# Hybrid block: normalised linear attention, multi-head attention and top-2 expert routing

A Trainium2 kernel in raw Bass, and a series of changes to it. Each change is traced through the code, then its result is given.

The kernel takes 16 images through a group-normalised linear attention, a layer-normalised eight-head attention and a mixture of eight experts with two per token. Each engine runs its own program over the images, offset in time by `t`, and semaphores order the engines and the DMAs. Queries and keys are split into three bf16 parts, stored by `sp` to `scr`, and loaded back stacked into `qst` and `kst`, rings of three slots, so that one matmul sums six part products. `max_scores` on `pe` computes the scores whose row maxima `row_max` on `dve` takes; their negated parts come back through `mrow` as three further rows of `qst`, which `exp_scores` multiplies with rows of ones in `kst`. Routed rows are scattered into `slots` in DRAM, and the experts then run on 39 tiles of 256 rows.

## The inputs

The reference program's inputs, by name, type and shape:

~~~text
x: float32 [16, 128, 16, 16]
L0_conv_Wq: float32 [16, 128]
L0_conv_bq: float32 [16]
L0_conv_Wk: float32 [16, 128]
L0_conv_bk: float32 [16]
L0_conv_Wv: float32 [128, 128]
L0_conv_bv: float32 [128]
L0_conv_gamma: float32 [1]
L1_attn_Wq: float32 [128, 128]
L1_attn_Wk: float32 [128, 128]
L1_attn_Wv: float32 [128, 128]
L1_attn_Wo: float32 [128, 128]
L1_ffn_router_w: float32 [128, 8]
L1_ffn_router_b: float32 [8]
L1_ffn_w1: float32 [8, 128, 256]
L1_ffn_b1: float32 [8, 256]
L1_ffn_wg: float32 [8, 256, 256]
L1_ffn_bg: float32 [8, 256]
L1_ffn_wv: float32 [8, 256, 256]
L1_ffn_bv: float32 [8, 256]
L1_ffn_w2: float32 [8, 256, 128]
L1_ffn_b2: float32 [8, 128]
~~~

## The kernel

This version passes the check below. Parts that the changes do not touch are left out, as marked.

~~~python
from contextlib import ExitStack
import concourse.bass as bass
import numpy as np
from concourse import mybir
F32 = mybir.dt.float32
F32R = mybir.dt.float32r
BF16 = mybir.dt.bfloat16
U32 = mybir.dt.uint32
I32 = mybir.dt.int32
ALU = mybir.AluOpType
ACT = mybir.ActivationFunctionType
AX = mybir.AxisListType
B = 16
C = 128
N = 256
P = 128
TPB = N // P
NT = B * TPB
TOK = B * N
KD = 16
H = 8
HD = 16
E = 8
TOP = 2
FF = 256
GN_EPS = 1e-5
LN_EPS = 1e-5
SCALE = 0.25
RING = 3
STACK = 6 * HD
QROWS = STACK + 3
LOADS = 5
PART = 32
ROW = C + 2
PAIR = 2 * P
SLOTS = TOK + PAIR
MAXT = TOK // PAIR
ST = 39
assert ST >= (TOP * TOK + E * (PAIR - 1)) // PAIR
LANES = 12
WORDS = -(-ST // 8)
ROUTE = 22
GN = ((0, 1), (1, 4), (4, 8), (8, B))
RAMP = 4
LAST_GROUP = RAMP + 1
EXPERT_AT = {2: 2, 3: 3, 4: 6, 5: 9, 6: 12, 7: 16}
SPARE = ST - TOP * TOK // PAIR
PADS = E + SPARE
FIRST_COLS = (("gavg", P), ("ident", P), ("wkv", C + KD), ("wq", KD), ("bkv", C + KD), ("bq", 1), ("gamma", 1))
LATER_COLS = (("lower", P), ("awq", C), ("awk", C), ("awv", C), ("awo", 2 * C), ("rw", E), ("rb", E),
              ("target", 2 * NT), ("prefer", E), ("first_slot", E), ("step", MAXT), ("upto", E * E),
              ("tile_no", ST), ("powers", 8))
N_FIRST = sum(n for _, n in FIRST_COLS)
N_COLS = N_FIRST + sum(n for _, n in LATER_COLS)
def need(eng, sem, items, per=1, cap=None):
    v = items * per
    if isinstance(v, int):
        if cap is not None:
            v = min(v, cap * per)
        if v <= 0:
            return
    eng.wait_ge(sem, v)
def done(eng, sem, images, per=1, extra=0):
    v = images * per + extra
    if isinstance(v, int):
        v = min(v, B * per)
        if v <= 0:
            return
    eng.wait_ge(sem, v)
def waits_after(eng, met, waits, most=None):
# ... lines 71 to 83 left out
def done_after(eng, met, *waits):
    waits_after(eng, met, waits, B)
def need_after(eng, met, *waits):
    waits_after(eng, met, waits)
def part(t, a):
    return t[:, a:6 - a:5 - 2 * a, :]
def halves(t):
    return t[:].rearrange("p (a n) -> p a n", a=2)
def live(b):
    return not isinstance(b, int) or 0 <= b < B
def within(j):
    return not isinstance(j, int) or 0 <= j < ST
def pick(t, i, n=1):
    return t[:, bass.ds(i, n), :].rearrange("p a n -> p (a n)")
def front(b):
    return RAMP <= b < B
def steps(eng, step, last, first=RAMP - 1):
    for t in range(first, last):
        step(t, t % 2)
def expert_words(eng, packed):
    return [eng.value_load(packed[0:1, g:g + 1], min_val=0, max_val=E ** 8 - 1) for g in range(WORDS)]
def expert_of(eng, words, j):
    return eng.snap((words[j // 8] // E ** (j % 8)) % E)
def constants():
    row = np.arange(P)
    pad = np.zeros((PADS + 1, PAIR, ROW), np.float32)
    pad.view(np.uint32)[PADS] = 0x3F803F80
    pad.view(np.uint32)[:PADS, :, C + 1] = TOP * TOK + np.arange(PADS * PAIR).reshape(PADS, PAIR)
    tok = NT * row[:, None, None] + np.arange(NT)[None, None, :] + TOK * np.arange(TOP)[None, :, None]
    tables = {
        "gavg": np.kron(np.eye(P // 4), np.full((4, 4), 0.25)), "ident": np.eye(P),
# ... lines 115 to 122 left out
def hybrid_block(nc, x, cols, w1_t, b1, wg, bg, wv, bv2, w2, b2, pad, out):
    ctx = ExitStack()
    with ctx:
        def sb(name, shape, dt=F32):
            return ctx.enter_context(nc.sbuf_tensor(name, shape, dt))
        def ps(name, shape, dt=F32):
            return ctx.enter_context(nc.psum_tensor(name, shape, dt))
        def sem(name):
            return ctx.enter_context(nc.semaphore(name))
        X = sb("X", [P, B, N])
        T = sb("T", [P, NT, C])
        A = sb("A", [P, E, 2 * FF])
# ... lines 135 to 217 left out
        table_b = sb("table_b", [P, ST], I32)
        qst = sb("qst", [P, RING, H * N], BF16)
        kst = sb("kst", [P, RING, H * N], BF16)
        vring = sb("vring", [P, RING, TPB * C])
        prob = sb("prob", [P, H, TPB, N])
        MX = [ps(f"MX{i}", [P, 2, N]) for i in range(2)]
        EX = [ps(f"EX{i}", [P, 2, N]) for i in range(2)]
        PV = ps("PV", [P, 2, N])
        W = [ps(f"W{i}", [P, 512]) for i in range(3)]
        scr = nc.dram_tensor("qk_parts", (B, 6, P, N), BF16, kind="Internal").ap()
        slots = nc.dram_tensor("slots", (E * SLOTS + SPARE * PAIR, ROW), F32, kind="Internal").ap()
        res = nc.dram_tensor("res", (TOP * TOK + PADS * PAIR, C), F32, kind="Internal").ap()
# ... lines 230 to 246 left out
        def pair_of_rows(t, flat):
            return t[:].rearrange(flat)[:, 0:2 * ROW].rearrange("p (k c) -> p k c", c=ROW)
        xt_more = sb("xt_more", [P, LANES - 6, 2, ROW])
        xt = ([pair_of_rows(t, "p k n -> p (k n)") for t in kvT] + [pair_of_rows(t, "p a r -> p (a r)") for t in oT]
# ... lines 251 to 258 left out
        gT = [gT_both[:, p] for p in range(2)]
        yb = [sb(f"yb{p}", [P, 2, C]) for p in range(2)]
        ys = [sb(f"ys{p}", [P, 2, C]) for p in range(4)]
        fold_w = [wgv[:], Ae_both[:], gT_both[:].rearrange("p q k n -> p q (k n)"),
                  xt_more[:].rearrange("p l k c -> p (l k c)")[:, 0:4 * FF].rearrange("p (k n) -> p k n", k=FF // P)]
        fold_w += [X[:, 4 * i:4 * i + 4, :].rearrange("p (k h) n -> p k (h n)", k=FF // P) for i in range(E - 4)]
        fold_1 = [w1s[:]] + [v[:] for v in ys] + [v[:] for v in yb] + [xT[0][:].rearrange("p (k c) -> p k c", c=C)]
        brow = [v[:] for v in rest]
        y0 = X[:].rearrange("p b n -> p (b n)").rearrange("p (t c) -> p t c", c=C)
        spare = prob[:].rearrange("p h k n -> p (h k n)")
        past = spare[:, 0:ST * E].rearrange("p (j e) -> p j e", e=E)
        pastn = spare[:, ST * E:2 * ST * E].rearrange("p (j e) -> p j e", e=E)
        cmp_ = spare[:, 2 * ST * E:2 * ST * E + E * MAXT].rearrange("p (e j) -> p e j", e=E)
        y1 = prob[:].rearrange("p h k n -> p (h k n)").rearrange("p (t c) -> p t c", c=C)
        banks = [t[:].rearrange("p a n -> p (a n)") for t in (*MX, *EX)] + [
            PV[:].rearrange("p a n -> p (a n)"), W[0][:], W[1][:], W[2][:]]
        gate_b = [t[:] for t in EX]
        val_b = [PV[:], W[0][:].rearrange("p (a n) -> p a n", a=2)]
        y_b = [W[1 + p][:, 0:2 * C].rearrange("p (k c) -> p k c", c=C) for p in range(2)]
        fin = [t[:].rearrange("p r n -> p (r n)").bitcast(F32)[:, 0:B // 2 * N].rearrange("p (b n) -> p b n", n=N)
               for t in (qst, kst)]
        names = """one_ld x_ld0 x_ld1 x_ld2 x_ld3 warm_ok f_ld c_ld z_pool z_dve g_bn g_ag g_sq g_m2 g_mm g_all g_sqm g_var
            g_eps g_rstd g_shift idb_ok xn_ok xs_ok kv_mm kv_ok q_mm q_ok vk_mm vk_ok out_mm x1_ok
            t1_mm T_ok bn1 agg1 nm1_ok ve1_ok rs1_ok nb1_ok tn1_ok t2_mm xnT_ok qk_mm hi_ok rest_ok
            mid_ok lo_ok v_mm v_ok vaug_ok parts_st stack_ld0 stack_ld1 mx_mm mx_ok mp0 mr0 mp1 mp2 mT_mm mT_ok
            mrow_ld ex_mm ex_ok pv_mm oT_ok rden_ok onrm_ok ao_ok wo_mm t2_ok bn2 agg2 nm2_ok ve2_ok
            rs2_ok nb2_ok tn2_ok t3_mm x2T_ok rt_mm lg_ok z_cum ones_ok w_ld fold_ld0 fold_ld1 fold_ld2 fold_ld3 fold_ld4 fold_ld5 fold_ld6 fold_ld7 bgv_ld bgvT_mm bgvT_ok
            fold_mm A_ok fbias_mm brow_ok browT_mm bias_ok route lexp_ok rank_mm copy_ok tag_ok gate_ok
            row_st0 row_st1 cend_ok cnt_mm cnt_ok tab tab_ok pad_st pad2_st slot_ld0 slot_ld1
            slot_ld2 slot_ld3 slot_ld4 slot_ld5 slot_ld6 slot_ld7 slot_ld8 slot_ld9 slot_ld10 slot_ld11 xT_mm xT_ok Ae_ok gate_mm val_mm sg_ok gT_ok
            y_mm yb_ok ys_ok b2_ld res_st0 res_st1 res_st2 res_st3 sum fin_mm fin_ok out_st
            y_ld0 y_ld1 y_ld2 y_ld3""".split()
        s = {n: sem(n) for n in names}
        def pad_slots(eng, experts, pad_ok):
            eng.wait_ge(s["cnt_ok"], 1)
            for e in experts:
                n_e = eng.value_load(cnt_i[0:1, e:e + 1], min_val=0, max_val=TOK)
                eng.dma_start(slots[bass.ds(n_e + e * SLOTS, PAIR), :], pad[e]).then_inc(s[pad_ok], 16)
        def rows_sent(eng, b, q):
            if not isinstance(b, int) or b >= 0:
                eng.wait_ge(s[f"row_st{q}"], TOP * TPB * ((b - q) * 8 + 16))
        block = ctx.enter_context(nc.Block())
        @block.sync
        def _(sp):
            def load_images(g):
                lo, hi = GN[g]
                sp.dma_start(X[:, lo:hi, :], x[lo:hi].rearrange("b c n -> c b n")).then_inc(s[f"x_ld{g}"], 16)
            def load_expert(e):
                if e >= 4:
                    sp.wait_ge(s["xn_ok"], 4 * (e - 3))
                    sp.wait_ge(s["xs_ok"], 4 * (e - 3))
                sp.dma_start(fold_1[e], w1_t[e].rearrange("(k f) d -> f k d", f=P)).then_inc(s[f"fold_ld{e}"], 16)
                for n, w in enumerate((wg, wv)):
                    sp.dma_start(fold_w[e][:, :, n * FF:(n + 1) * FF], w[e].rearrange("(k f) n -> f k n", f=P)
                                 ).then_inc(s[f"fold_ld{e}"], 16)
            for g in range(len(GN)):
                load_images(g)
            sp.dma_start(kst[STACK:QROWS, :, :].rearrange("p r n -> p (r n)").bitcast(F32),
                         pad[PADS].rearrange("p c -> (p c)")[0:(QROWS - STACK) * RING * H * N // 2].rearrange(
                             "(p n) -> p n", p=QROWS - STACK)).then_inc(s["one_ld"], 16)
            load_expert(0)
            load_expert(1)
            def step(t, p):
                b, q = t - 4, p
                if live(b):
                    ring = b % RING if isinstance(b, int) else sp.snap(b % RING)
                    done(sp, s["mT_ok"], b + 1)
                    sp.dma_start(qst[STACK:QROWS, ring, :].rearrange("a (r t) -> a r t", t=P), mrow[q][:]).then_inc(s["mrow_ld"], 16)
                b = t - 2
                if live(b):
                    ring = b % RING if isinstance(b, int) else sp.snap(b % RING)
                    done_after(sp, (s["x_ld0"], 16), (s["parts_st"], b + 1, 16),
                               (s["ex_mm"], b - RING + 1, H))
                    src = scr[b].rearrange("a (d h) t -> a d (h t)", h=H)
                    half = 4 * HD
                    def twice(v):
                        return v.rearrange("(o a) d n -> o (a d) n", o=1).broadcast_to([2, v.shape[0] * HD, H * N])
                    for dst, lo, hi, v in ((qst, 0, half, twice(src[0:2])), (qst, half, STACK, src[0:3:2]),
                                           (kst, 0, half // 2, twice(src[4:5])), (kst, half // 2, half, twice(src[5:6])),
                                           (kst, half, STACK, src[3:6:2])):
                        sp.dma_start(dst[lo:hi, ring, :], v).then_inc(s[f"stack_ld{b % 2}"], 16)
                b, q = t - 1, 1 - p
                if live(b):
                    done(sp, s["hi_ok"], b + 1)
                    done(sp, s["mid_ok"], b + 1)
                    done(sp, s["lo_ok"], b + 1)
                    sp.dma_start(scr[bass.ds(b, 1)].rearrange("o a p t -> (o p) a t"),
                                 parts[q][:]).then_inc(s["parts_st"], 16)
                for e, at in EXPERT_AT.items():
                    if t == at:
                        load_expert(e)
                if t == RAMP + 1:
                    sp.dma_start(b1c[:], b1.rearrange("e f k -> f e k")).then_inc(s["bgv_ld"], 16)
                    for n, v in enumerate((bg, bv2)):
                        sp.dma_start(bgvr[2 * E * n:2 * E * (n + 1), :], v.rearrange("e (k f) -> (e k) f", f=P)
                                     ).then_inc(s["bgv_ld"], 16)
                if t == RAMP + 4:
                    sp.dma_start(b2s[:], b2.partition_broadcast(P)).then_inc(s["b2_ld"], 16)
                if t == RAMP + 6:
                    sp.dma_start(slots[E * SLOTS:, :].rearrange("(a r) c -> a (r c)", a=P),
                                 pad[E:PADS].rearrange("t p c -> (t p) c").rearrange("(a r) c -> a (r c)", a=P)
                                 ).then_inc(s["pad_st"], 16)
                if t == RAMP:
                    sp.dma_start(w2s[:], w2.rearrange("e (k f) c -> f e k c", f=P)).then_inc(s["w_ld"], 16)
            steps(sp, step, B + 5, 0)
# ... lines 364 to 374 left out
            for j in range(ST):
# ... lines 376 to 378 left out
                first = sp.value_load(table_b[0:1, j:j + 1], min_val=0, max_val=E * SLOTS + (SPARE - 1) * PAIR)
                sp.dma_start(xt[j % LANES], slots[bass.ds(first, PAIR), :].rearrange("(p k) c -> p k c", k=2)
                             ).then_inc(s[f"slot_ld{j % LANES}"], 16)
            for lane in range(4):
# ... lines 383 to 397 left out
        def _(pool):
# ... lines 399 to 402 left out
            for p in range(2):
                pool.memset(vaug[p][:, :, :, HD:HD + 1], 1.0).then_inc(s["z_pool"], 1)
            def group_roots(lo, hi, again):
                pool.wait_ge(s["g_eps"], again + 1)
                pool.tensor_tensor(grstd[:, lo:hi], gvar[:, lo:hi], neg_half[:, lo:hi],
                                   ALU.pow).then_inc(s["g_rstd"], 1)
            group_roots(*GN[0], 0)
# ... lines 410 to 413 left out
            def scatter_rows(b, q, n):
                done_after(pool, met, (s["route"], b + 1, ROUTE), (s["copy_ok"], b + 1),
                           (s["tag_ok"], b + 1), (s["gate_ok"], b + 1))
                for k in range(TPB):
                    pool.indirect_dma_start(
                        out=slots, out_offset=bass.IndirectOffsetOnAxis(ap=dest[q][:, n, k:k + 1], axis=0),
                        in_=rows[q][:, n, k, :], in_offset=None).then_inc(s[f"row_st{q}"], 16)
            def lo_parts(b, q):
                done(pool, s["mid_ok"], b + 1)
                done(pool, s["parts_st"], b - 1, 16)
                pool.tensor_tensor(part(parts[q], 2), halves(rest[q]), part(parts[q], 1),
                                   ALU.subtract).then_inc(s["lo_ok"], 1)
            def root_of_t(b):
                root(b, b % 2, nm1, ve1, rs1, nb1, "nm1_ok", "ve1_ok", "rs1_ok", "nb1_ok", "tn1_ok")
            def step(t, p):
# ... lines 429 to 443 left out
                if live(b):
                    m = mneg[q][:].rearrange("p h k -> p (h k)")
                    done_after(pool, met, (s["mx_ok"], b + 1, H), (s["mT_mm"], b - 1))
                    pool.tensor_scalar(mparts[q][:, 0, :], m, 1.0, 0.0, ALU.mult, ALU.add).then_inc(s["mp0"], 1)
                    done(pool, s["mp0"], b + 1)
                    pool.tensor_tensor(mrest[q][:], m, mparts[q][:, 0, :], ALU.subtract).then_inc(s["mr0"], 1)
                    done_after(pool, met, (s["mr0"], b + 1))
                    pool.tensor_scalar(mparts[q][:, 1, :], mrest[q][:], 1.0, 0.0, ALU.mult,
                                       ALU.add).then_inc(s["mp1"], 1)
                    done(pool, s["mp1"], b + 1)
                    pool.tensor_tensor(mparts[q][:, 2, :], mrest[q][:], mparts[q][:, 1, :],
                                       ALU.subtract).then_inc(s["mp2"], 1)
                if t == LAST_GROUP:
                    group_roots(*GN[3], 3)
# ... lines 458 to 463 left out
            def root(b, q, nm, ve, rs, nb, nm_ok, ve_ok, rs_ok, nb_ok, used):
                done(pool, s[used], b - 1, TPB)
                done(pool, s[ve_ok], b + 1)
                pool.tensor_tensor(rs[q][:], ve[q][:], neg_half[:, 0:TPB], ALU.pow).then_inc(s[rs_ok], 1)
                done(pool, s[nm_ok], b + 1)
                done(pool, s[rs_ok], b + 1)
                pool.tensor_tensor(nb[q][:], nm[q][:], rs[q][:], ALU.mult).then_inc(s[nb_ok], 1)
# ... lines 471 to 486 left out
        def _(act):
# ... lines 488 to 490 left out
            def head_exp(b, h):
                done(act, s["ex_mm"], b, H, h + 1)
                done(act, s["pv_mm"], b - 1, 2, h // 4 + 1)
                act.activation(prob[:, h, :, :], EX[h % 2][:], ACT.Exp, scale=SCALE).then_inc(s["ex_ok"], 1)
            def norm_x(b, p):
                for g in range(len(GN)):
                    if b == GN[g][0]:
                        act.wait_ge(s["g_shift"], 2 * (g + 1))
                done(act, s["q_mm"], b - 1)
                act.activation(xn[p][:], pick(X, b), ACT.Identity, scale=grstd[:, bass.ds(b, 1)],
                               bias=gshift[:, bass.ds(b, 1)]).then_inc(s["xn_ok"], 1)
            def norm_plus_x(b, p):
                done(act, s["x1_ok"], b - 1)
                act.activation(xs[p][:], pick(X, b), ACT.Identity, scale=grstd1[:, bass.ds(b, 1)],
                               bias=gshift[:, bass.ds(b, 1)]).then_inc(s["xs_ok"], 1)
            def layer_norm(b, q, rs, nb, tn, nb_ok, tn_ok, used):
                done_after(act, (s["c_ld"], 16), (s[nb_ok], b + 1), (s[used], b - 1))
                for k in range(TPB):
                    act.activation(tn[:, k, :], pick(T, TPB * b + k), ACT.Identity, scale=rs[q][:, k:k + 1],
                                   bias=nb[q][:, k:k + 1]).then_inc(s[tn_ok], 1)
            def first_norm(b, q):
                layer_norm(b, q, rs1, nb1, tn1[q], "nb1_ok", "tn1_ok", "t2_mm")
            def normed_columns(b, q):
                done(act, s["t2_mm"], b + 1)
                done(act, s["v_mm"], b - 1)
                act.copy(xnT[q][:], W[0][:, 0:N]).then_inc(s["xnT_ok"], 1)
            def vk_columns(b, q):
                done(act, s["vk_mm"], b + 1)
                done(act, s["out_mm"], b - 1)
                act.activation(vkz[q][0:KD, :], W[1][0:KD, 0:C], ACT.Copy,
                               scale=gamma_c).then_inc(s["vk_ok"], 1)
            def query(b, q, bank):
                done(act, s["q_mm"], b + 1)
                act.activation(qz[q][0:KD, :], bank, ACT.Identity, bias=bq_c).then_inc(s["q_ok"], 1)
            def rows_of_t(b):
                done(act, s["t1_mm"], b + 1)
                act.copy(pick(T, TPB * b, TPB), W[2][:, 0:N]).then_inc(s["T_ok"], 1)
            def hi_parts(b, q):
                done(act, s["qk_mm"], b + 1)
                done(act, s["parts_st"], b - 1, 16)
                act.copy(part(parts[q], 0), halves(W[0])).then_inc(s["hi_ok"], 1)
            def mid_parts(b, q):
                done(act, s["rest_ok"], b + 1)
                act.copy(part(parts[q], 1), halves(rest[q])).then_inc(s["mid_ok"], 1)
            def values(b, bank):
                done(act, s["v_mm"], b + 1)
                done(act, s["vaug_ok"], b - RING + 1)
                act.copy(pick(vring, b % RING), bank).then_inc(s["v_ok"], 1)
            def folded(*experts):
                for e in experts:
                    act.wait_ge(s["fold_mm"], e + 1)
                    act.copy(pick(A, e), MX[e % 2][:].rearrange("p a n -> p (a n)")).then_inc(s["A_ok"], 1)
            def step(t, p):
# ... lines 544 to 571 left out
                if live(b):
                    done(act, s["tn2_ok"], b + 1, TPB)
                    act.copy(rows[q][:, 1, :, 0:C], rows[q][:, 0, :, 0:C]).then_inc(s["copy_ok"], 1)
                    act.copy(rows[q][:, :, :, C + 1].bitcast(U32), tgt[:, :, bass.ds(TPB * b, TPB)]).then_inc(s["tag_ok"], 1)
                if live(t - 1):
                    mid_parts(t - 1, o)
                b, q = t - 4, p
                if live(b):
                    done(act, s["v_ok"], b + 1)
                    done(act, s["pv_mm"], b - 1, 2)
                    act.copy(vaug[q][:, :, :, 0:HD].rearrange("p k h d -> p (k h) d"),
                             pick(vring, b % RING).rearrange("p (r d) -> p r d", d=HD)
                             ).then_inc(s["vaug_ok"], 1)
                if t == B + 3:
                    folded(0, 1)
# ... lines 587 to 591 left out
                    for k in range(TPB):
                        act.activation(lexp[q][:, k, :], lg[q][:, k, :], ACT.Exp,
                                       bias=lneg[q][:, k, :]).then_inc(s["lexp_ok"], 1)
                if e:
                    for h in range(3):
                        head_exp(t - 4, h)
                if front(t):
                    rows_of_t(t)
                if e:
                    head_exp(t - 4, 3)
                    head_exp(t - 4, 4)
                if e:
                    head_exp(t - 4, 5)
                if t >= RAMP and live(t + 1):
                    norm_x(t + 1, o)
                if e:
                    head_exp(t - 4, 6)
                if e:
                    head_exp(t - 4, 7)
                if t >= RAMP and live(t + 1):
                    norm_plus_x(t + 1, o)
                b, q = t - 3, o
                if live(b):
                    done(act, s["mT_mm"], b + 1)
                    done(act, s["mrow_ld"], b - 1, 16)
                    act.copy(mrow[q][:], W[2][0:3 * H * TPB, 0:P // 2].bitcast(BF16)).then_inc(s["mT_ok"], 1)
                if t == B + 4:
                    folded(4, 5)
                if t == B + 5:
                    folded(6, 7)
            act.wait_ge(s["f_ld"], 16)
            act.dma_start(cs[:, N_FIRST:], cols[:, N_FIRST:]).then_inc(s["c_ld"], 16)
            norm_x(0, 0)
            norm_plus_x(0, 0)
            spare_q, spare_v = EX[0][0:KD, 0, :], PV[:, 0, :]
            query(0, 0, spare_q)
            vk_columns(0, 0)
            rows_of_t(0)
            norm_x(1, 1)
            first_norm(0, 0)
            normed_columns(0, 0)
            query(1, 1, spare_q)
            vk_columns(1, 1)
            norm_plus_x(1, 1)
            hi_parts(0, 0)
            norm_x(2, 0)
            rows_of_t(1)
            mid_parts(0, 0)
            values(0, spare_v)
# ... lines 641 to 657 left out
            words = expert_words(act, packed)
            act.wait_ge(s["lo_ok"], B)
            act.wait_ge(s["fold_mm"], E)
            act.wait_ge(s["fbias_mm"], E)
            act.wait_ge(s["bias_ok"], 2)
            for j in range(-2, ST + 1):
# ... lines 664 to 669 left out
                if within(i):
# ... lines 671 to 673 left out
                    for k in range(2):
                        act.activation(sg[q][:, k, :], gate_b[q][:, k, :], ACT.Silu,
                                       bias=bias[:, bass.ds(e, 1), k:k + 1].rearrange("p o n -> p (o n)")
                                       ).then_inc(s["sg_ok"], 1)
                i, q = j - 1, (j - 1) % 2
# ... lines 679 to 689 left out
        def _(dve):
            for z in (qz[0], qz[1], vkz[0], vkz[1]):
                dve.memset(z[:], 0.0).then_inc(s["z_dve"], 1)
            for z in (cum[1], mask[1]):
                dve.memset(z[:], 0.0).then_inc(s["z_cum"], 1)
            def channel_stats(lo, hi):
                for b in range(lo, hi):
                    for g in range(len(GN)):
                        if b == GN[g][0]:
                            dve.wait_ge(s[f"x_ld{g}"], 16)
                    dve.bn_stats(gstat[:, b, :], X[:, b, :]).then_inc(s["g_bn"], 1)
            def channel_moments(lo, hi, again):
                dve.wait_ge(s["g_bn"], hi)
                for b in range(lo, hi):
                    dve.bn_aggr(gagg[:, b, :], gstat[:, b, :]).then_inc(s["g_ag"], 1)
                dve.wait_ge(s["g_ag"], hi)
                v = slice(lo, hi)
                dve.tensor_tensor(gtmp[:, v], gagg[:, v, 0], gagg[:, v, 0], ALU.mult).then_inc(s["g_sq"], 1)
                dve.wait_ge(s["g_sq"], again + 1)
                dve.tensor_tensor(gagg[:, v, 1], gagg[:, v, 1], gtmp[:, v], ALU.add).then_inc(s["g_m2"], 1)
            def group_variance(lo, hi, again, means=None):
                v = slice(lo, hi)
                if means is None:
# ... lines 713 to 720 left out
                dve.tensor_scalar(gvar[:, v], gvar[:, v], GN_EPS, None, ALU.add).then_inc(s["g_eps"], 1)
            def group_scales(lo, hi, again):
                v = slice(lo, hi)
                dve.wait_ge(s["g_rstd"], again + 1)
                dve.scalar_tensor_tensor(gshift[:, v], gall[:, v, 0], -1.0, grstd[:, v], ALU.mult,
                                         ALU.mult).then_inc(s["g_shift"], 1)
                dve.tensor_scalar(grstd1[:, v], grstd[:, v], 1.0, None, ALU.add).then_inc(s["g_shift"], 1)
# ... lines 728 to 734 left out
            def over(v, n):
                return v.broadcast_to([P, v.shape[1], n])
            def along(v, k):
                return v.rearrange("p (o n) -> p o n", o=1).broadcast_to([P, k, v.shape[1]])
            def router(b, q):
                n = [0]
                def did(ins):
                    n[0] += 1
                    ins.then_inc(s["route"], 1)
                def wait():
                    done(dve, s["route"], b, ROUTE, n[0])
# ... lines 746 to 802 left out
            def row_max(b, p, c):
                k, pair = c // 4, c % 4
                done(dve, s["mx_mm"], b, H, c + 1)
                if c == 0:
                    done(dve, s["mp2"], b - 1)
                dve.tensor_reduce(mneg[p][:, 2 * pair:2 * pair + 2, k], MX[c % 2][:], AX.X, ALU.max,
                                  negate=True).then_inc(s["mx_ok"], 1)
            def stats(b, q, st, ag, ve, nm, ready, bn, agg, ve_ok, nm_ok, used, route):
                done_after(dve, met, (s[ready], b + 1))
# ... lines 812 to 821 left out
            def key_values(b, q):
                done(dve, s["kv_mm"], b + 1)
                done(dve, s["vk_mm"], b - 1)
                dve.tensor_tensor(kvT[q][:], W[1][:, 0:TPB * (C + KD)].rearrange("p (k n) -> p k n", k=TPB),
                                  bkv_b.rearrange("p (o n) -> p o n", o=1).broadcast_to([P, TPB, C + KD]),
                                  ALU.add).then_inc(s["kv_ok"], 1)
            def first_sum(b, q):
                done(dve, s["out_mm"], b + 1)
                done(dve, s["xs_ok"], b + 1)
                done(dve, s["t1_mm"], b - 1)
                dve.tensor_tensor(x1[q][:], W[1][:, 0:N], xs[q][:], ALU.add).then_inc(s["x1_ok"], 1)
            def first_stats(b, q, route):
                stats(b, q, st1, ag1, ve1, nm1, "T_ok", "bn1", "agg1", "ve1_ok", "nm1_ok", "nb1_ok", route)
            def remainder(b, q):
                done(dve, s["hi_ok"], b + 1)
                done(dve, s["lo_ok"], b - 1)
                dve.tensor_tensor(halves(rest[q]), halves(W[0]), part(parts[q], 0),
                                  ALU.subtract).then_inc(s["rest_ok"], 1)
            def bias_rows(i):
                dve.wait_ge(s["lo_ok"], B)
                dve.wait_ge(s["fbias_mm"], 4 * i + 4)
                dve.tensor_copy(brow[i], EX[i][:].rearrange("p a n -> p (a n)")).then_inc(s["brow_ok"], 1)
            def bias_columns(i):
                dve.wait_ge(s["browT_mm"], i + 1)
                v = EX[i][:].rearrange("p a n -> p (a n)").rearrange("p (e m r) -> p e m r", e=E // 2, r=32)
                dve.tensor_tensor(bias[:, 4 * i:4 * i + 4, :].rearrange("p e (n k) -> p e n k", n=2),
                                  v[:, :, :, 0].rearrange("p e (n k) -> p e n k", n=2),
                                  bgv[:, 4 * i:4 * i + 4], ALU.add).then_inc(s["bias_ok"], 1)
            def step(t, p):
                o = 1 - p
                m = live(t - 3)
                def row_maxima(*cs):
                    if m:
                        for c in cs:
                            row_max(t - 3, o, c)
# ... lines 857 to 862 left out
                if live(b):
# ... lines 864 to 867 left out
                    done(dve, s["oT_ok"], b + 1)
                    dve.reciprocal(rden[q][:], oT[q][:, :, HD]).then_inc(s["rden_ok"], 1)
                if t == B + 3:
                    dve.wait_ge(s["bgvT_mm"], 1)
# ... lines 872 to 893 left out
                def maximum(c):
                    next(route, None)
                    row_maxima(c)
                    next(route, None)
# ... lines 898 to 958 left out
            def tab(ins):
                n_tab[0] += 1
                ins.then_inc(s["tab"], 1)
                dve.wait_ge(s["tab"], n_tab[0])
# ... lines 963 to 966 left out
            dve.tensor_copy(cnt_i[:], cnt[:]).then_inc(s["cnt_ok"], 1)
            tab(dve.tensor_tensor(cmp_, cnt[:].rearrange("p (e o) -> p e o", o=1).broadcast_to([P, E, MAXT]),
                                  along(slot_step, E), ALU.is_gt))
            tab(dve.tensor_reduce(tiles_e[:], cmp_, AX.X, ALU.add))
            tab(dve.tensor_tensor(upto[:], along(tiles_e[:], E), upto_c.rearrange("p (a b) -> p a b", a=E),
                                  ALU.mult))
            tab(dve.tensor_reduce(ends[:], upto[:], AX.X, ALU.add))
            tab(dve.tensor_tensor(past, tile_no.rearrange("p (j o) -> p j o", o=1).broadcast_to([P, ST, E]),
                                  along(ends[:], ST), ALU.is_ge))
            tab(dve.tensor_reduce(te[:], past, AX.X, ALU.add))
# ... lines 977 to 993 left out
            for j in range(-2, ST + 1):
# ... lines 995 to 999 left out
                if within(i):
# ... lines 1001 to 1003 left out
                    for k in range(2):
                        dve.wait_ge(s["sg_ok"], 2 * i + k + 1)
                        dve.scalar_tensor_tensor(gT[q][:, k, :], val_b[q][:, k, :],
                                                 bias[:, bass.ds(e, 1), 2 + k:3 + k].rearrange("p o n -> p (o n)"),
                                                 sg[q][:, k, :], ALU.add, ALU.mult).then_inc(s["gT_ok"], 1)
                i, q = j - 1, (j - 1) % 2
                if within(i):
                    e = expert_of(dve, words, i)
                    need(dve, s["ys_ok"], i - 1, 2)
                    dve.wait_ge(s["y_mm"], i + 1)
                    dve.tensor_tensor(yb[q][:], y_b[q], b2s[:, bass.ds(e, 1), :].broadcast_to([P, 2, C]),
                                      ALU.add).then_inc(s["yb_ok"], 1)
            for g in range(8):
                if g % 2 == 0:
                    dve.wait_ge(s[f"y_ld{g // 2}"], 32)
                v = slice(g * (NT // 8), (g + 1) * (NT // 8))
                dve.tensor_tensor(y0[:, v, :], y0[:, v, :], y1[:, v, :], ALU.add).then_inc(s["sum"], 1)
        @block.tensor
        def _(pe):
            def group_means(lo, hi, again, means=None):
                pe.wait_ge(s["g_m2"], again + 1)
                if means is None:
                    means = MX[0][:, 0, 2 * lo:2 * hi]
                pe.matmul(means, gavg, gagg[:, lo:hi, :].rearrange("p b k -> p (b k)"),
                          start=True, stop=True).then_inc(s["g_mm"], 1)
            pe.wait_ge(s["f_ld"], 16)
            group_means(*GN[0], 0)
            pe.wait_ge(s["z_dve"], 4)
            def stack(t, b, h, lo=0, n=N, rows=STACK):
                v = t[0:rows, bass.ds(b % RING, 1), h * N + lo:h * N + lo + n]
                return v.rearrange("p o n -> p (o n)")
            def max_scores(b, c):
                k, pair = c // 4, c % 4
                if c == 0:
                    pe.wait_ge(s[f"stack_ld{b % 2}"], 16 * LOADS * (b // 2 + 1))
                done(pe, s["mx_ok"], b, H, c - 1)
                if b == 0 and c == 0:
                    pe.wait_ge(s["g_all"], 3)
                for u in range(2):
                    h = 2 * pair + u
                    mm = pe.matmul(MX[c % 2][:, u, :], stack(qst, b, h, k * P, P), stack(kst, b, h),
                                   start=True, stop=True)
                mm.then_inc(s["mx_mm"], 1)
            def exp_scores(b, h):
                if h == 0:
                    done(pe, s["mrow_ld"], b + 1, 16)
                done(pe, s["ex_ok"], b, H, h - 1)
                for k in range(TPB):
                    mm = pe.matmul(EX[h % 2][:, k, :], stack(kst, b, h, k * P, P, QROWS),
                                   stack(qst, b, h, rows=QROWS), start=True, stop=True)
                mm.then_inc(s["ex_mm"], 1)
            def weigh(b, q, g):
                if g == 0:
                    done(pe, s["vaug_ok"], b + 1)
                    done(pe, s["oT_ok"], b)
                done(pe, s["ex_ok"], b, H, 4 * g + 4)
                for k in range(TPB):
                    for j in range(4):
                        mm = pe.matmul(PV[32 * j:32 * j + 32, g, :], vaug[q][:, k, 4 * g + j, :],
                                       prob[:, 4 * g + j, k, :], start=(k == 0), stop=(k == TPB - 1))
                mm.then_inc(s["pv_mm"], 1)
            def key_values(b, q):
                done(pe, s["xn_ok"], b + 1)
                done(pe, s["x1_ok"], b)
                for k in range(TPB):
                    mm = pe.matmul(W[1][:, k * (C + KD):(k + 1) * (C + KD)], xn[q][:, k * P:(k + 1) * P],
                                   wkv, start=True, stop=True)
                mm.then_inc(s["kv_mm"], 1)
            def query(b, q, bank):
                if b < RAMP:
                    done(pe, s["q_ok"], b)
                pe.matmul(bank, wq, xn[q][:], start=True, stop=True).then_inc(s["q_mm"], 1)
            def value_by_key(b, q):
                done(pe, s["kv_ok"], b + 1)
                for k in range(TPB):
                    mm = pe.matmul(W[1][0:KD, 0:C], kvT[q][:, k, C:C + KD], kvT[q][:, k, 0:C],
                                   start=(k == 0), stop=(k == TPB - 1))
                mm.then_inc(s["vk_mm"], 1)
            def conv_output(b, q):
                done(pe, s["vk_ok"], b + 1)
                done(pe, s["q_ok"], b + 1)
                pe.matmul(W[1][:, 0:N], vkz[q][:], qz[q][:], start=True, stop=True).then_inc(s["out_mm"], 1)
            def rows_of_t(b, q):
                done(pe, s["x1_ok"], b + 1)
                if b < RAMP:
                    done(pe, s["T_ok"], b)
                for k in range(TPB):
                    mm = pe.transpose(W[2][:, k * P:(k + 1) * P], x1[q][:, k * P:(k + 1) * P], ident)
                mm.then_inc(s["t1_mm"], 1)
            def normed_columns(b, q):
                done(pe, s["tn1_ok"], b + 1, TPB)
                for k in range(TPB):
                    mm = pe.transpose(W[0][:, k * P:(k + 1) * P], tn1[q][:, k, :], ident)
                mm.then_inc(s["t2_mm"], 1)
            def query_keys(b, q):
                done(pe, s["xnT_ok"], b + 1)
                pe.matmul(W[0][:, 0:N], awq, xnT[q][:], start=True, stop=True)
                pe.matmul(W[0][:, N:2 * N], awk, xnT[q][:], start=True, stop=True).then_inc(s["qk_mm"], 1)
            def values(b, q, bank):
                if b < RAMP:
                    done(pe, s["v_ok"], b)
                for k in range(TPB):
                    mm = pe.matmul(bank[:, k * C:(k + 1) * C], xnT[q][:, k * P:(k + 1) * P], awv,
                                   start=True, stop=True)
                mm.then_inc(s["v_mm"], 1)
            def fold(e, k):
                if k == 0:
                    pe.wait_ge(s[f"fold_ld{e}"], 48)
                    pe.wait_ge(s["mx_ok"], B * H)
                    need(pe, s["A_ok"], e - 1)
                    if e == 1:
                        pe.wait_ge(s["bgvT_ok"], 1)
                mm = pe.matmul(MX[e % 2][:].rearrange("p a n -> p (a n)"), fold_1[e][:, k, :], fold_w[e][:, k, :],
                               start=(k == 0), stop=(k == FF // P - 1))
                if k == FF // P - 1:
                    mm.then_inc(s["fold_mm"], 1)
            def fold_whole(*experts):
                for e in experts:
                    for k in range(FF // P):
                        fold(e, k)
            def fold_bias(*experts):
                for e in experts:
                    pe.wait_ge(s[f"fold_ld{e}"], 48)
                    pe.wait_ge(s["ex_ok"], B * H)
                    i, at = e // 4, e % 4 * P
                    for k in range(FF // P):
                        for n in range(4):
                            mm = pe.matmul(EX[i][32 * n:32 * n + 32].rearrange("p a n -> p (a n)")[:, at:at + P],
                                           b1c[:, e, k:k + 1].broadcast_to([P, 32]),
                                           fold_w[e][:, k, n * P:(n + 1) * P],
                                           start=(k == 0), stop=(k == FF // P - 1))
                    mm.then_inc(s["fbias_mm"], 1)
            def bias_to_columns(i):
                pe.wait_ge(s["brow_ok"], i + 1)
                for n in range(4):
                    mm = pe.transpose(EX[i][:].rearrange("p a n -> p (a n)")[:, n * P:(n + 1) * P],
                                      brow[i][:, n * P:(n + 1) * P], ident)
                mm.then_inc(s["browT_mm"], 1)
            def step(t, p):
                o = 1 - p
                def maxima(*cs):
                    if live(t - 3):
                        for c in cs:
                            max_scores(t - 3, c)
                def exps(*hs):
                    if live(t - 4):
                        for h in hs:
                            exp_scores(t - 4, h)
# ... lines 1152 to 1160 left out
                if live(b):
                    done_after(pe, (s["c_ld"], 16), (s["mp2"], b + 1), (s["T_ok"], t), (s["v_ok"], t - 1))
                    pe.transpose(W[2][0:3 * H * TPB, 0:P // 2].bitcast(BF16),
                                 mparts[q][:].rearrange("p a r -> p (a r)"), idb[:]).then_inc(s["mT_mm"], 1)
                b, q = t - 7, o
                if live(b):
# ... lines 1167 to 1193 left out
                if t == B + 3:
                    pe.wait_ge(s["bgv_ld"], 48)
                    pe.wait_ge(s["mx_ok"], B * H)
                    pe.transpose(MX[1][:, 0, 0:4 * E], bgvr[:], ident[0:4 * E, 0:4 * E]).then_inc(s["bgvT_mm"], 1)
                    fold_whole(0)
# ... lines 1199 to 1349 left out
def kernel(**inputs):
# ... lines 1351 to 1354 left out
    def by_head(w):
        return w.T.reshape(C, H, HD).transpose(0, 2, 1).reshape(C, C)
# ... lines 1357 to 1375 left out
    for name, v in arrays.items():
        arrays[name] = v = np.ascontiguousarray(v)
        aps[name] = nc.dram_tensor(f"in_{name}", v.shape, mybir.dt.from_np(v.dtype), kind="ExternalInput").ap()
    out = nc.dram_tensor("out_0_dram", (B, C, N), F32, kind="ExternalOutput").ap()
# ... lines 1380 to 1383 left out
~~~

## The check

Each version is built for the chip and then run in the instruction-level simulator with its race detector on. The run must end, and the outputs must be finite and agree with the reference within bounds. A version can fail by a data race (a PSUM bank conflict among them), a semaphore race, a deadlock, NaN or inf, wrong values, a read of memory that it has not written, or a refusal by the build. The simulator fills memory that was never written with NaN and refuses most reads of bytes that still belong to an earlier tile.

## Change 1, to the kernel above

~~~diff
--- before.py
+++ after.py
@@ -29,7 +29,7 @@
 RING = 3
 STACK = 6 * HD
 QROWS = STACK + 3
-LOADS = 5
+LOADS = 6
 PART = 32
 ROW = C + 2
 PAIR = 2 * P
@@ -280,7 +280,7 @@
         names = """one_ld x_ld0 x_ld1 x_ld2 x_ld3 warm_ok f_ld c_ld z_pool z_dve g_bn g_ag g_sq g_m2 g_mm g_all g_sqm g_var
             g_eps g_rstd g_shift idb_ok xn_ok xs_ok kv_mm kv_ok q_mm q_ok vk_mm vk_ok out_mm x1_ok
             t1_mm T_ok bn1 agg1 nm1_ok ve1_ok rs1_ok nb1_ok tn1_ok t2_mm xnT_ok qk_mm hi_ok rest_ok
-            mid_ok lo_ok v_mm v_ok vaug_ok parts_st stack_ld0 stack_ld1 mx_mm mx_ok mp0 mr0 mp1 mp2 mT_mm mT_ok
+            mid_ok lo_ok v_mm v_ok vaug_ok parts_st stack_ld mx_mm mx_ok mp0 mr0 mp1 mp2 mT_mm mT_ok
             mrow_ld ex_mm ex_ok pv_mm oT_ok rden_ok onrm_ok ao_ok wo_mm t2_ok bn2 agg2 nm2_ok ve2_ok
             rs2_ok nb2_ok tn2_ok t3_mm x2T_ok rt_mm lg_ok z_cum ones_ok w_ld fold_ld0 fold_ld1 fold_ld2 fold_ld3 fold_ld4 fold_ld5 fold_ld6 fold_ld7 bgv_ld bgvT_mm bgvT_ok
             fold_mm A_ok fbias_mm brow_ok browT_mm bias_ok route lexp_ok rank_mm copy_ok tag_ok gate_ok
@@ -323,20 +323,24 @@
                 if live(b):
                     ring = b % RING if isinstance(b, int) else sp.snap(b % RING)
                     done(sp, s["mT_ok"], b + 1)
-                    sp.dma_start(qst[STACK:QROWS, ring, :].rearrange("a (r t) -> a r t", t=P), mrow[q][:]).then_inc(s["mrow_ld"], 16)
+                    for part in range(3):
+                        d = qst[STACK + part:STACK + part + 1, bass.ds(ring, 1), :]
+                        sp.dma_start(d.rearrange("p o (r t) -> p (o r) t", t=P),
+                                     mrow[q][part * H * TPB:(part + 1) * H * TPB, :]
+                                     ).then_inc(s["mrow_ld"], 16)
                 b = t - 2
                 if live(b):
                     ring = b % RING if isinstance(b, int) else sp.snap(b % RING)
                     done_after(sp, (s["x_ld0"], 16), (s["parts_st"], b + 1, 16),
                                (s["ex_mm"], b - RING + 1, H))
-                    src = scr[b].rearrange("a (d h) t -> a d (h t)", h=H)
-                    half = 4 * HD
-                    def twice(v):
-                        return v.rearrange("(o a) d n -> o (a d) n", o=1).broadcast_to([2, v.shape[0] * HD, H * N])
-                    for dst, lo, hi, v in ((qst, 0, half, twice(src[0:2])), (qst, half, STACK, src[0:3:2]),
-                                           (kst, 0, half // 2, twice(src[4:5])), (kst, half // 2, half, twice(src[5:6])),
-                                           (kst, half, STACK, src[3:6:2])):
-                        sp.dma_start(dst[lo:hi, ring, :], v).then_inc(s[f"stack_ld{b % 2}"], 16)
+                    src = scr[bass.ds(b, 1)].rearrange("o a (d h) t -> (o a d) h t", h=H)
+                    for dst, runs in ((qst, ((0, 3), (0, 2), (0, 1))), (kst, ((3, 6), (4, 6), (5, 6)))):
+                        row = 0
+                        for lo, hi in runs:
+                            n = (hi - lo) * HD
+                            sp.dma_start(dst[row:row + n, bass.ds(ring, 1), :].rearrange("p o (h t) -> p (o h) t", h=H),
+                                         src[lo * HD:hi * HD]).then_inc(s["stack_ld"], 16)
+                            row += n
                 b, q = t - 1, 1 - p
                 if live(b):
                     done(sp, s["hi_ok"], b + 1)
@@ -1035,7 +1039,7 @@
             def max_scores(b, c):
                 k, pair = c // 4, c % 4
                 if c == 0:
-                    pe.wait_ge(s[f"stack_ld{b % 2}"], 16 * LOADS * (b // 2 + 1))
+                    done(pe, s["stack_ld"], b + 1, 16 * LOADS)
                 done(pe, s["mx_ok"], b, H, c - 1)
                 if b == 0 and c == 0:
                     pe.wait_ge(s["g_all"], 3)
@@ -1046,7 +1050,7 @@
                 mm.then_inc(s["mx_mm"], 1)
             def exp_scores(b, h):
                 if h == 0:
-                    done(pe, s["mrow_ld"], b + 1, 16)
+                    done(pe, s["mrow_ld"], b + 1, 48)
                 done(pe, s["ex_ok"], b, H, h - 1)
                 for k in range(TPB):
                     mm = pe.matmul(EX[h % 2][:, k, :], stack(kst, b, h, k * P, P, QROWS),
~~~

The change splits each image's `mrow` load into three DMAs, rebuilds the `qst`/`kst` loads as six DMAs, and replaces two alternating semaphores with one `stack_ld`. Two things are to be checked: whether `stack_ld` at `16 * LOADS` per image in `max_scores` means all six loads of image `b` have landed, and whether `act` overwrites `mrow[q]` only after all three loads of image `b - 2` have read it.

In `sp`'s `step`, the six loads of image `b` go out at `t = b + 2`, 16 each, so images 0 to `b` add 96(b + 1), the count `max_scores` waits for. Behind them in that step stands the `parts_st` store of image `b + 1`. The loads of `b + 1` wait for `parts_st` at 16(b + 2), the sum of all stores issued by then.

That store spans 128 partitions, hence 16 DMA engines. The Trainium skill's page "DMA: Bandwidth & Descriptors" states that an engine's semaphore increment lands only after every earlier write of that engine. The loads of `b` have therefore landed before any load of `b + 1` starts, and the wait means all six.

The `act` copy for image `b` waits for only 16(b - 1). Earlier in that step `head_exp(t - 4, h)` waits for `ex_mm` of image b - 1, and `exp_scores` there waited for `mrow_ld` at 48b, all that images 0 to b - 1 add. Image `b`'s own loads need this copy's `mT_ok`. The three loads of b - 2 have finished, and `mrow[q]` is free.

Verdict: it passes the check.

Result: the version passed the check.

## Change 2, on top of change 1

~~~diff
--- before.py
+++ after.py
@@ -323,11 +323,8 @@
                 if live(b):
                     ring = b % RING if isinstance(b, int) else sp.snap(b % RING)
                     done(sp, s["mT_ok"], b + 1)
-                    for part in range(3):
-                        d = qst[STACK + part:STACK + part + 1, bass.ds(ring, 1), :]
-                        sp.dma_start(d.rearrange("p o (r t) -> p (o r) t", t=P),
-                                     mrow[q][part * H * TPB:(part + 1) * H * TPB, :]
-                                     ).then_inc(s["mrow_ld"], 16)
+                    sp.dma_start(qst[STACK:QROWS, ring, :].rearrange("a (r t) -> a r t", t=P), mrow[q][:]
+                                 ).then_inc(s["mrow_ld"], 16)
                 b = t - 2
                 if live(b):
                     ring = b % RING if isinstance(b, int) else sp.snap(b % RING)
@@ -1050,7 +1047,7 @@
                 mm.then_inc(s["mx_mm"], 1)
             def exp_scores(b, h):
                 if h == 0:
-                    done(pe, s["mrow_ld"], b + 1, 48)
+                    done(pe, s["mrow_ld"], b + 1, 16)
                 done(pe, s["ex_ok"], b, H, h - 1)
                 for k in range(TPB):
                     mm = pe.matmul(EX[h % 2][:, k, :], stack(kst, b, h, k * P, P, QROWS),
~~~

The change merges the three `mrow` loads of an image back into one DMA and sets the wait in `exp_scores` to 16 per image. Two things are to be checked: whether every wait on `mrow_ld`, on `pe` and on `act`, matches the increments now made per image, and whether the single DMA puts the rows of `mrow[q]` into `qst[STACK:QROWS, ring, :]` in the order `exp_scores` reads.

The load of image `b` adds 16 to `mrow_ld` once, and `exp_scores(b, 0)` waits for 16(b + 1), the sum for images 0 to `b`. The load of `b + 1` needs the `mT_ok` of the `act` copy in step `b + 4`. That copy stands behind `head_exp(t - 4, h)` of image `b`, which waits for `ex_mm` and so for `exp_scores(b, 0)`. One load is in flight at a time, so the count names it. The `act` wait of 16(b - 1) covers images up to b - 2, the previous user of `mrow[q]`.

`mparts[q]` is transposed as `"p a r -> p (a r)"`, so row 16a + r of `mrow[q]` is part a of block r = 2h + k. The DMA walks these 48 rows in order into a [3, 16, 128] view: row 16a + r lands in partition `STACK` + a, columns 128r to 128r + 127. `exp_scores` reads columns 256h to 256h + 255 over `QROWS` rows, whose last three hold blocks 2h and 2h + 1 of the three parts.

Verdict: it passes the check.

Result: the version passed the check.

## Change 3, on top of change 1

~~~diff
--- before.py
+++ after.py
@@ -617,7 +617,7 @@
                 b, q = t - 3, o
                 if live(b):
                     done(act, s["mT_mm"], b + 1)
-                    done(act, s["mrow_ld"], b - 1, 16)
+                    done(act, s["mrow_ld"], b - 1, 48)
                     act.copy(mrow[q][:], W[2][0:3 * H * TPB, 0:P // 2].bitcast(BF16)).then_inc(s["mT_ok"], 1)
                 if t == B + 4:
                     folded(4, 5)
@@ -1050,7 +1050,7 @@
                 mm.then_inc(s["mx_mm"], 1)
             def exp_scores(b, h):
                 if h == 0:
-                    done(pe, s["mrow_ld"], b + 1, 48)
+                    done(pe, s["mrow_ld"], b + 1, 16)
                 done(pe, s["ex_ok"], b, H, h - 1)
                 for k in range(TPB):
                     mm = pe.matmul(EX[h % 2][:, k, :], stack(kst, b, h, k * P, P, QROWS),
~~~

The change raises the `mrow_ld` wait before the `act` copy into `mrow[q]` from 16 to 48 per image and lowers the one in `exp_scores` from 48 to 16. Two things are to be checked: whether `exp_scores` reads `qst[STACK:QROWS]` only after all three loads of image `b` have landed, and whether the `act` wait can always be met before `sp` needs the next `mT_ok`.

For each image `sp` issues three DMAs, one for each of the `qst` rows `STACK`, `STACK + 1` and `STACK + 2`, and each adds 16 to `mrow_ld`: 48 per image. `exp_scores(0, 0)` now waits for 16, and its matmul reads `QROWS` rows, so all three. No wait stands between the three DMAs, and the Trainium skill's page "DMA: Bandwidth & Descriptors" states that completion is not FIFO per issuing engine. The 16 may come from the load of row `STACK`, or from that of `STACK + 2` while another row is still being written. The wait cannot tell these apart.

Later images are worse off: for b = 1 the wait of 32 lies below the 48 that image 0 brings alone. Image 0 comes first on `pe`, so its wait is met first.

The `act` copy for image `b` waits for 48(b - 1). The loads of b - 2 need `mT_ok` at b - 1, which `act` posted two steps earlier, so no circle closes there. The semaphore race in `exp_scores` decides.

Verdict: it fails with a semaphore race.

Result: the version failed with a semaphore race.

~~~text
SemaphoreRace: PE (I-8281) waits for semaphore $161 mrow_ld >= 16, which can be met by SP (I-98) (incremented it to 16) and also by SP (I-100) (incremented it to 48): on hardware the wait may pass after either.
~~~

## Change 4, on top of change 1

~~~diff
--- before.py
+++ after.py
@@ -617,7 +617,7 @@
                 b, q = t - 3, o
                 if live(b):
                     done(act, s["mT_mm"], b + 1)
-                    done(act, s["mrow_ld"], b - 1, 16)
+                    done(act, s["mrow_ld"], b - 1, 48)
                     act.copy(mrow[q][:], W[2][0:3 * H * TPB, 0:P // 2].bitcast(BF16)).then_inc(s["mT_ok"], 1)
                 if t == B + 4:
                     folded(4, 5)
~~~

The change raises the `mrow_ld` wait before the `act` copy into `mrow[q]` from 16 to 48 per image. Two things are to be checked: whether `sp` can issue all three loads of image `b - 2` without needing anything `act` does after this wait, and whether the new count means that those loads have finished reading `mrow[q]` when the copy overwrites it.

The copy for image `b` stands at the end of `act` step `b + 3`. `sp` issues the three loads of image b - 2 in its step `b + 2`, after `mT_ok` has reached b - 1, and `act` posts that count with its copy in step `b + 1`, two steps before this wait. Earlier in step `b + 3`, `act` also runs `head_exp(t - 4, h)` for image b - 1, which waits for `ex_mm`. `exp_scores(b - 1, 0)` on `pe` raises it only after its own wait for `mrow_ld` at 48b. When `act` arrives the semaphore already stands at 48b, so the wait for 48(b - 1) cannot block.

Three loads of 16 make 48 per image, and images 0 to b - 1 make 48b. The loads of image `b` need the `mT_ok` of the very copy being guarded, so none of them can have counted. A value of 48b therefore means that every load up to image b - 1 has landed, those of b - 2 included. A landed load has read its source, and `mrow[q]` may be overwritten.

Verdict: it passes the check.

Result: the version passed the check.

## Change 5, on top of change 2

~~~diff
--- before.py
+++ after.py
@@ -29,7 +29,7 @@
 RING = 3
 STACK = 6 * HD
 QROWS = STACK + 3
-LOADS = 6
+LOADS = 5
 PART = 32
 ROW = C + 2
 PAIR = 2 * P
~~~

The change sets `LOADS` from 6 to 5, which lowers the `stack_ld` count that `max_scores` waits for to 80 per image. Two things are to be checked: whether that count implies that every `qst` and `kst` load `sp` issues for image `b` has landed before `max_scores` reads them, and whether `exp_scores` is likewise ordered after all of those loads.

For each image the loop over `runs` issues six DMAs: three into `qst` and three into `kst`, of 48, 32 and 16 rows each. Each adds 16 to `stack_ld`, so an image brings 96. With `LOADS` at 5, `max_scores(0, 0)` waits for 80. The first five loads can supply that, and so can the last five with the first, `qst` rows 0 to 47, still in flight. Nothing waits between the six, and the order of issue does not fix the order of landing. The matmul reads all `STACK` = 96 rows of both tensors, so it may read rows that have not arrived.

The gap widens by 16 per image: for image 5 the wait is 480, which images 0 to 4 already bring, so none of that image's own loads is awaited.

`exp_scores` waits for `mrow_ld` and `ex_ok` and names no count of these loads. It runs a step after `max_scores` of the same image, so the first wait that two sets of loads can satisfy is the one in `max_scores` for image 0. That is a semaphore race.

Verdict: it fails with a semaphore race.

Result: the version failed with a semaphore race.

~~~text
SemaphoreRace: PE (I-8169) waits for semaphore $152 stack_ld >= 80, which can be met by SP (I-69) (incremented it to 16), SP (I-70) (incremented it to 32), SP (I-71) (incremented it to 48), SP (I-72) (incremented it to 64), SP (I-73) (incremented it to 80) and also by SP (I-70) (incremented it to 32), SP (I-71) (incremented it to 48), SP (I-72) (incremented it to 64), SP (I-73) (incremented it to 80), SP (I-74) (incremented it to 96): on hardware the wait may pass after either.
~~~
